# Selective scan: residual add moved into PSUM with a ScalarE write-back, and row-norm statistics finished on GpSimd

A Trainium2 kernel in raw Bass, reviewed for correctness before it was run.

## The reference

~~~python
import numpy as np
import jax
import jax.numpy as jnp
def _softmax(x, axis=-1):
    return jax.nn.softmax(x, axis=axis)
def _gelu(x):
    return jax.nn.gelu(x, approximate=True)
def _silu(x):
    return jax.nn.silu(x)
def _sigmoid(x):
    return jax.nn.sigmoid(x)
def _layernorm(x, axis=-1, eps=1e-05):
    m = jnp.mean(x, axis=axis, keepdims=True)
    v = jnp.var(x, axis=axis, keepdims=True)
    return (x - m) / jnp.sqrt(v + eps)
def _scatter_add(tgt, idx, src, axis=0):
    return tgt.at[idx].add(src)
def _segment_sum(src, seg, n):
    return jax.ops.segment_sum(src, seg, n)
kernel_name = 'mk_macaron_d2_jaxref_r8_441be5'
def setup_inputs(seed: int=0):
    np.random.seed(seed)
    _w = jnp.asarray
    def _L0_attn_setup():
        import jax, jax.numpy as jnp
        import numpy as np
        DIM = 128
        HEADS = 16
        THS = 0.5
        C = float(np.e) * float(np.sqrt(1.0 / DIM))
        def _pm_c(key, shape):
            return jnp.where(jax.random.bernoulli(key, 0.5, shape), C, -C).astype(jnp.float32)
        key = jax.random.key(seed)
        ks = jax.random.split(key, 7)
        b, n = (2, 256)
        return {'x': jax.random.normal(ks[0], (b, n, DIM), jnp.float32), 'qkv_weight': _pm_c(ks[1], (3 * DIM, DIM)), 'qkv_weight_mask': jax.random.normal(ks[2], (3 * DIM, DIM), jnp.float32), 'out_weight': _pm_c(ks[3], (DIM, DIM)), 'out_weight_mask': jax.random.normal(ks[4], (DIM, DIM), jnp.float32), 'out_bias': _pm_c(ks[5], (DIM,)), 'out_bias_mask': jax.random.normal(ks[6], (DIM,), jnp.float32)}
    _L0_attn_in = _L0_attn_setup()
    def _L0_ffn_setup():
        import jax, jax.numpy as jnp
        import numpy as np
        E = 8
        D = 128
        DO = 128
        R = 64
        H = 32
        B, T = (8, 256)
        key = jax.random.key(seed)
        ks = jax.random.split(key, 12)
        s = lambda k, shape, fan: jax.random.normal(k, shape, jnp.float32) / np.sqrt(fan)
        return {'x': jax.random.normal(ks[0], (B, T, D), jnp.float32), 'W_base': s(ks[1], (D, DO), D), 'b_base': jnp.zeros((DO,), jnp.float32), 'Wd1': s(ks[2], (E, D, H), D), 'bd1': jnp.zeros((E, H), jnp.float32), 'Wd2': s(ks[3], (E, H, D), H), 'bd2': jnp.zeros((E, D), jnp.float32), 'Wa_down': s(ks[4], (E, D, R), D), 'ba_down': jnp.zeros((E, R), jnp.float32), 'Wa_up': s(ks[5], (E, R, DO), R), 'ba_up': jnp.zeros((E, DO), jnp.float32)}
    _L0_ffn_in = _L0_ffn_setup()
    def _L1_attn_setup():
        import jax, jax.numpy as jnp
        import numpy as np
        from jax import lax
        B, L, D, N, DT_RANK = (2, 256, 128, 16, 64)
        def _scan_op(l, r):
            g_l, h_l = l
            g_r, h_r = r
            return (g_l * g_r, g_r * h_l + h_r)
        key = jax.random.key(seed)
        ks = jax.random.split(key, 8)
        x = jax.random.normal(ks[0], (B, L, D), dtype=jnp.float32)
        conv_kernel = jax.random.normal(ks[1], (3, 1, D), dtype=jnp.float32) * (1.0 / np.sqrt(3.0))
        A_log = jnp.log(jnp.repeat(jnp.arange(1, N + 1, dtype=jnp.float32)[None, :], D, axis=0))
        W_bc = jax.random.normal(ks[2], (D, 2 * N), dtype=jnp.float32) * (1.0 / np.sqrt(D))
        b_bc = jnp.zeros((2 * N,), dtype=jnp.float32)
        Dcoeff = jnp.ones((D,), dtype=jnp.float32)
        W_dt = jax.random.normal(ks[3], (D, DT_RANK), dtype=jnp.float32) * (1.0 / np.sqrt(D))
        b_dt = jnp.zeros((DT_RANK,), dtype=jnp.float32)
        W_dtp = jax.random.normal(ks[4], (DT_RANK, D), dtype=jnp.float32) * (1.0 / np.sqrt(DT_RANK))
        u01 = jax.random.uniform(ks[5], (D,), dtype=jnp.float32, minval=0.001, maxval=0.1)
        b_dtp = u01 + jnp.log(1.0 - jnp.exp(-u01))
        return {'x': x, 'conv_kernel': conv_kernel, 'A_log': A_log, 'W_bc': W_bc, 'b_bc': b_bc, 'Dcoeff': Dcoeff, 'W_dt': W_dt, 'b_dt': b_dt, 'W_dtp': W_dtp, 'b_dtp': b_dtp}
    _L1_attn_in = _L1_attn_setup()
    def _L1_ffn_setup():
        import jax, jax.numpy as jnp
        import numpy as np
        H = 128
        I = 4 * H
        E = 8
        K = 2
        B, S = (2, 128)
        STD = 0.02 / np.sqrt(H)
        key = jax.random.key(seed)
        ks = jax.random.split(key, 8)
        x = jax.random.normal(ks[0], (B, S, H), dtype=jnp.float32)
        gate_w = jax.random.normal(ks[1], (H, E), dtype=jnp.float32) * STD
        bias = jnp.zeros((E,), dtype=jnp.float32)
        up_w = jax.random.normal(ks[2], (E, H, I), dtype=jnp.float32) * STD
        up_b = jnp.zeros((E, I), dtype=jnp.float32)
        down_w = jax.random.normal(ks[3], (E, I, H), dtype=jnp.float32) * STD
        down_b = jnp.zeros((E, H), dtype=jnp.float32)
        sw_up = jax.random.normal(ks[4], (H, I), dtype=jnp.float32) * STD
        sb_up = jnp.zeros((I,), dtype=jnp.float32)
        sw_down = jax.random.normal(ks[5], (I, H), dtype=jnp.float32) * STD
        sb_down = jnp.zeros((H,), dtype=jnp.float32)
        return {'x': x, 'gate_w': gate_w, 'bias': bias, 'up_w': up_w, 'up_b': up_b, 'down_w': down_w, 'down_b': down_b, 'sw_up': sw_up, 'sb_up': sb_up, 'sw_down': sw_down, 'sb_down': sb_down}
    _L1_ffn_in = _L1_ffn_setup()
    _d = {'L0_attn_x': _L0_attn_in['x'], 'L0_attn_qkv_weight': _L0_attn_in['qkv_weight'], 'L0_attn_qkv_weight_mask': _L0_attn_in['qkv_weight_mask'], 'L0_attn_out_weight': _L0_attn_in['out_weight'], 'L0_attn_out_weight_mask': _L0_attn_in['out_weight_mask'], 'L0_attn_out_bias': _L0_attn_in['out_bias'], 'L0_attn_out_bias_mask': _L0_attn_in['out_bias_mask'], 'L0_ffn_W_base': _L0_ffn_in['W_base'], 'L0_ffn_b_base': _L0_ffn_in['b_base'], 'L0_ffn_Wd1': _L0_ffn_in['Wd1'], 'L0_ffn_bd1': _L0_ffn_in['bd1'], 'L0_ffn_Wd2': _L0_ffn_in['Wd2'], 'L0_ffn_bd2': _L0_ffn_in['bd2'], 'L0_ffn_Wa_down': _L0_ffn_in['Wa_down'], 'L0_ffn_ba_down': _L0_ffn_in['ba_down'], 'L0_ffn_Wa_up': _L0_ffn_in['Wa_up'], 'L0_ffn_ba_up': _L0_ffn_in['ba_up'], 'L1_attn_conv_kernel': _L1_attn_in['conv_kernel'], 'L1_attn_A_log': _L1_attn_in['A_log'], 'L1_attn_W_bc': _L1_attn_in['W_bc'], 'L1_attn_b_bc': _L1_attn_in['b_bc'], 'L1_attn_Dcoeff': _L1_attn_in['Dcoeff'], 'L1_attn_W_dt': _L1_attn_in['W_dt'], 'L1_attn_b_dt': _L1_attn_in['b_dt'], 'L1_attn_W_dtp': _L1_attn_in['W_dtp'], 'L1_attn_b_dtp': _L1_attn_in['b_dtp'], 'L1_ffn_gate_w': _L1_ffn_in['gate_w'], 'L1_ffn_bias': _L1_ffn_in['bias'], 'L1_ffn_up_w': _L1_ffn_in['up_w'], 'L1_ffn_up_b': _L1_ffn_in['up_b'], 'L1_ffn_down_w': _L1_ffn_in['down_w'], 'L1_ffn_down_b': _L1_ffn_in['down_b'], 'L1_ffn_sw_up': _L1_ffn_in['sw_up'], 'L1_ffn_sb_up': _L1_ffn_in['sb_up'], 'L1_ffn_sw_down': _L1_ffn_in['sw_down'], 'L1_ffn_sb_down': _L1_ffn_in['sb_down']}
    _x0 = _d['L0_attn_x']
    _d['L0_attn_x'] = jax.random.normal(jax.random.fold_in(jax.random.key(seed), 1), (8, 512, 128), dtype=_x0.dtype)
    del _x0
    return _d
def reference(L0_attn_x, L0_attn_qkv_weight, L0_attn_qkv_weight_mask, L0_attn_out_weight, L0_attn_out_weight_mask, L0_attn_out_bias, L0_attn_out_bias_mask, L0_ffn_W_base, L0_ffn_b_base, L0_ffn_Wd1, L0_ffn_bd1, L0_ffn_Wd2, L0_ffn_bd2, L0_ffn_Wa_down, L0_ffn_ba_down, L0_ffn_Wa_up, L0_ffn_ba_up, L1_attn_conv_kernel, L1_attn_A_log, L1_attn_W_bc, L1_attn_b_bc, L1_attn_Dcoeff, L1_attn_W_dt, L1_attn_b_dt, L1_attn_W_dtp, L1_attn_b_dtp, L1_ffn_gate_w, L1_ffn_bias, L1_ffn_up_w, L1_ffn_up_b, L1_ffn_down_w, L1_ffn_down_b, L1_ffn_sw_up, L1_ffn_sb_up, L1_ffn_sw_down, L1_ffn_sb_down):
    def _L0_attn_ref(x, qkv_weight, qkv_weight_mask, out_weight, out_weight_mask, out_bias, out_bias_mask):
        import jax, jax.numpy as jnp
        import numpy as np
        DIM = 128
        HEADS = 16
        THS = 0.5
        C = float(np.e) * float(np.sqrt(1.0 / DIM))
        def _pm_c(key, shape):
            return jnp.where(jax.random.bernoulli(key, 0.5, shape), C, -C).astype(jnp.float32)
        b, n, _ = x.shape
        h, d = (HEADS, DIM // HEADS)
        dt = x.dtype
        g_qkv = (jax.nn.sigmoid(qkv_weight_mask) > THS).astype(dt)
        qkv = jnp.einsum('bnk,ok->bno', x, g_qkv * qkv_weight)
        qkv = qkv.reshape(b, n, 3, h, d)
        q, k, v = (jnp.transpose(qkv[:, :, i], (0, 2, 1, 3)) for i in range(3))
        scale = DIM ** (-0.5)
        dots = jnp.einsum('bhid,bhjd->bhij', q, k) * scale
        attn = jax.nn.softmax(dots, axis=-1)
        out = jnp.einsum('bhij,bhjd->bhid', attn, v)
        out = jnp.transpose(out, (0, 2, 1, 3)).reshape(b, n, h * d)
        g_w = (jax.nn.sigmoid(out_weight_mask) > THS).astype(dt)
        g_b = (jax.nn.sigmoid(out_bias_mask) > THS).astype(dt)
        out = jnp.einsum('bnk,ok->bno', out, g_w * out_weight) + g_b * out_bias
        return out
    def _L0_ffn_ref(x, W_base, b_base, Wd1, bd1, Wd2, bd2, Wa_down, ba_down, Wa_up, ba_up):
        import jax, jax.numpy as jnp
        import numpy as np
        E = 8
        D = 128
        DO = 128
        R = 64
        H = 32
        B, T = (8, 256)
        base = jnp.einsum('btd,do->bto', x, W_base) + b_base
        h = jax.nn.relu(jnp.einsum('btd,edh->ebth', x, Wd1) + bd1[:, None, None, :])
        recon = jnp.einsum('ebth,ehd->ebtd', h, Wd2) + bd2[:, None, None, :]
        losses = jnp.mean((recon - x[None]) ** 2, axis=(2, 3))
        idx = jnp.argmin(losses, axis=0)
        a = jax.nn.relu(jnp.einsum('btd,bdr->btr', x, Wa_down[idx]) + ba_down[idx][:, None, :])
        adapter_out = jnp.einsum('btr,bro->bto', a, Wa_up[idx]) + ba_up[idx][:, None, :]
        return base + adapter_out
    def _L1_attn_ref(x, conv_kernel, A_log, W_bc, b_bc, Dcoeff, W_dt, b_dt, W_dtp, b_dtp):
        import jax, jax.numpy as jnp
        import numpy as np
        from jax import lax
        B, L, D, N, DT_RANK = (2, 256, 128, 16, 64)
        def _scan_op(l, r):
            g_l, h_l = l
            g_r, h_r = r
            return (g_l * g_r, g_r * h_l + h_r)
        u = lax.conv_general_dilated(x, conv_kernel, window_strides=(1,), padding='SAME', dimension_numbers=('NWC', 'WIO', 'NWC'), feature_group_count=D)
        u = jax.nn.silu(u)
        Acoeff = -jnp.exp(A_log)
        BC = u @ W_bc + b_bc
        Bcoeff, Ccoeff = jnp.split(BC, 2, axis=-1)
        dt = (u @ W_dt + b_dt) @ W_dtp + b_dtp
        dt = jnp.log1p(jnp.exp(dt))
        alpha = jnp.exp(jnp.einsum('dn,bld->bldn', Acoeff, dt))
        beta = jnp.einsum('bln,bld,bld->bldn', Bcoeff, x, dt)
        _, hs = lax.associative_scan(_scan_op, (alpha, beta), axis=1)
        y = jnp.einsum('bln,bldn->bld', Ccoeff, hs)
        y = y + x * Dcoeff[None, None, :]
        return y
    def _L1_ffn_ref(x, gate_w, bias, up_w, up_b, down_w, down_b, sw_up, sb_up, sw_down, sb_down):
        import jax, jax.numpy as jnp
        import numpy as np
        H = 128
        I = 4 * H
        E = 8
        K = 2
        B, S = (2, 128)
        STD = 0.02 / np.sqrt(H)
        b, s, h = x.shape
        xf = x.reshape(-1, h)
        T = xf.shape[0]
        scores = jax.nn.sigmoid(xf @ gate_w + bias)
        top_scores, top_idx = jax.lax.top_k(scores, K)
        top_scores = top_scores / (jnp.sum(top_scores, axis=-1, keepdims=True) + 1e-06)
        w = jnp.zeros((T, E), dtype=xf.dtype).at[jnp.arange(T)[:, None], top_idx].add(top_scores)
        up = jnp.einsum('th,ehi->tei', xf, up_w) + up_b
        hact = jax.nn.gelu(up, approximate=False)
        eo = jnp.einsum('tei,eih->teh', hact, down_w) + down_b
        combined = jnp.einsum('teh,te->th', eo * 0.1, w)
        shared = (jax.nn.gelu(xf @ sw_up + sb_up, approximate=False) @ sw_down + sb_down) * 0.1
        out = (shared + combined).reshape(b, s, h)
        out = out / (jnp.max(jnp.abs(out), axis=-1, keepdims=True) + 1e-06)
        return out
    x = L0_attn_x
    x = x + 0.5 * _L0_ffn_ref(_layernorm(x, axis=-1), L0_ffn_W_base, L0_ffn_b_base, L0_ffn_Wd1, L0_ffn_bd1, L0_ffn_Wd2, L0_ffn_bd2, L0_ffn_Wa_down, L0_ffn_ba_down, L0_ffn_Wa_up, L0_ffn_ba_up)
    x = x + _L0_attn_ref(_layernorm(x, axis=-1), L0_attn_qkv_weight, L0_attn_qkv_weight_mask, L0_attn_out_weight, L0_attn_out_weight_mask, L0_attn_out_bias, L0_attn_out_bias_mask)
    x = x + 0.5 * _L0_ffn_ref(_layernorm(x, axis=-1), L0_ffn_W_base, L0_ffn_b_base, L0_ffn_Wd1, L0_ffn_bd1, L0_ffn_Wd2, L0_ffn_bd2, L0_ffn_Wa_down, L0_ffn_ba_down, L0_ffn_Wa_up, L0_ffn_ba_up)
    x = x + 0.5 * _L1_ffn_ref(_layernorm(x, axis=-1), L1_ffn_gate_w, L1_ffn_bias, L1_ffn_up_w, L1_ffn_up_b, L1_ffn_down_w, L1_ffn_down_b, L1_ffn_sw_up, L1_ffn_sb_up, L1_ffn_sw_down, L1_ffn_sb_down)
    x = x + _L1_attn_ref(_layernorm(x, axis=-1), L1_attn_conv_kernel, L1_attn_A_log, L1_attn_W_bc, L1_attn_b_bc, L1_attn_Dcoeff, L1_attn_W_dt, L1_attn_b_dt, L1_attn_W_dtp, L1_attn_b_dtp)
    x = x + 0.5 * _L1_ffn_ref(_layernorm(x, axis=-1), L1_ffn_gate_w, L1_ffn_bias, L1_ffn_up_w, L1_ffn_up_b, L1_ffn_down_w, L1_ffn_down_b, L1_ffn_sw_up, L1_ffn_sb_up, L1_ffn_sw_down, L1_ffn_sb_down)
    return x
_drawn_inputs = setup_inputs
def setup_inputs(seed=0):
    import zlib
    import numpy as np
    out = dict(_drawn_inputs(seed))
    spreads = {'L0_ffn_b_base': (0.0, 0.1),
     'L0_ffn_bd1': (0.0, 0.1),
     'L0_ffn_bd2': (0.0, 0.1),
     'L0_ffn_ba_down': (0.0, 0.1),
     'L0_ffn_ba_up': (0.0, 0.1),
     'L1_attn_b_bc': (0.0, 0.322),
     'L1_attn_Dcoeff': (1.0, 0.2),
     'L1_attn_b_dt': (0.0, 0.8),
     'L1_ffn_bias': (0.0, 0.1),
     'L1_ffn_up_b': (0.0, 0.8),
     'L1_ffn_down_b': (0.0, 0.1),
     'L1_ffn_sb_up': (0.0, 0.8),
     'L1_ffn_sb_down': (0.0, 0.1)}
    factors = {'L1_ffn_up_w': 25.652, 'L1_ffn_down_w': 8.0, 'L1_ffn_sw_up': 8.0, 'L1_ffn_sw_down': 8.0}
    for name, (base, spread) in spreads.items():
        noise = np.random.default_rng([zlib.crc32(name.encode()), seed]).standard_normal(out[name].shape)
        drawn = base * np.exp(spread * noise) if base else spread * noise
        out[name] = jnp.asarray(drawn.astype(out[name].dtype))
    for name, factor in factors.items():
        out[name] = (out[name] * factor).astype(out[name].dtype)
    return out
~~~

## The kernel before

This version passed the check below.

Parts that the change does not touch are left out, as marked.

~~~python
from collections import namedtuple
from contextlib import ExitStack
import concourse.bass as bass
from concourse import mybir
ALU = mybir.AluOpType
ACT = mybir.ActivationFunctionType
AX = mybir.AxisListType
F32 = mybir.dt.float32
BF16 = mybir.dt.bfloat16
P = 128
NB, L, D = 8, 512, 128
NC = L // P
EPS = 1e-5
def record(**named):
    return namedtuple("Record", named)(**named)
def over_sequences(eng, step):
    step(0, None, 0)
    with eng.Fori(0, NB // 2 - 1) as i:
        step(2 * i + 1, 2 * i, 1)
        step(2 * i + 2, 2 * i + 1, 0)
    step(NB - 1, NB - 2, 1)
    step(None, NB - 1, 0)
# ... lines 23 to 78 left out
def take_scale(pool, g, t, b):
# ... lines 80 to 94 left out
    pool.tensor_tensor(g.rstd[:, b, :], var, g.neghalf[:, b, :], ALU.pow).then_inc(t.small, 1)
    pool.wait_ge(t.small, n + 8)
    pool.tensor_tensor(total, total, g.rstd[:, b, :], ALU.mult).then_inc(t.product, 1)
    pool.wait_ge(t.product, b + 1)
    pool.tensor_scalar(total, total, -0.5, None, ALU.mult).then_inc(t.shifted, 1)
def scale_rows(act, g, t, b, out):
    act.wait_ge(t.shifted, b + 1)
    for c in range(NC):
        last = act.activation(out[:, c, 0:D], g.X[:, b, c, :], ACT.Identity, bias=t.shift[:, b, c:c + 1],
# ... lines 104 to 112 left out
HALF = E0 // 2
WSEL = R0 + D + 1
BIAS_ROWS = 96
LOSSCOL = D + 1 + H0
S_AT = 384
XT_RING = 3
def adapter_weights(block, ctx, nc, g, w, ins, sem):
# ... lines 120 to 127 left out
    w2 = ctx.enter_context(nc.sbuf_tensor("aw_w2", [P, 2, D], F32))
    w2T = ctx.enter_context(nc.sbuf_tensor("aw_w2T", [P, 2, P], F32))
    block_mask = ctx.enter_context(nc.sbuf_tensor("aw_block", [P, HALF, H0], F32))
    own = ctx.enter_context(nc.sbuf_tensor("aw_own", [P, 2, HALF, H0], F32))
    base_row = ctx.enter_context(nc.sbuf_tensor("aw_base", [1, D], F32))
    base_at = ctx.enter_context(nc.sbuf_tensor("aw_base_at", [R0 + 1, D], F32))
    junk = ctx.enter_context(nc.sbuf_tensor("aw_junk", [P, E0], F32))
    bd1 = ctx.enter_context(nc.sbuf_tensor("aw_bd1", [BIAS_ROWS, E0 * H0], F32))
    bd1_rest = ctx.enter_context(nc.sbuf_tensor("aw_bd1_rest", [64, E0 * H0], F32))
    pT = ctx.enter_context(nc.psum_tensor("aw_pT", [P, 2, 512], F32))
    pW = ctx.enter_context(nc.psum_tensor("aw_pW", [P, 2, 512], F32))
    pB = ctx.enter_context(nc.psum_tensor("aw_pB", [P, 2, 512], F32))
# ... lines 140 to 192 left out
    def _(dve):
# ... lines 194 to 197 left out
        dve.wait_ge(bp, 1)
        dve.tensor_tensor(bd1_rest[:, :], bd1[0:64, :], w.bd1_parts[0:64, :], ALU.subtract).then_inc(bp, 1)
        dve.wait_ge(bp, 2)
        dve.tensor_copy(w.bd1_parts[0:64, :], bd1_rest[:, :]).then_inc(bp, 1)
# ... lines 202 to 221 left out
def adapter_ffn(nc, g, w, sem, tag, rows=None, lead=None, ins=None, ahead=None, experts=None, places=None):
# ... lines 223 to 226 left out
    with ExitStack() as ctx:
        def sb(name, shape):
            return ctx.enter_context(nc.sbuf_tensor(f"{tag}_{name}", shape, F32))
        def ps(name, shape):
            return ctx.enter_context(nc.psum_tensor(f"{tag}_{name}", shape, F32))
# ... lines 232 to 289 left out
        def _(pe):
# ... lines 291 to 312 left out
            def step(new, old, par):
# ... lines 314 to 348 left out
                if old is not None:
                    pe.wait_ge(s.a_ready, old + 1)
                    pe.wait_ge(s.y_free, old + 1)
                    for c in range(NC):
                        pe.matmul(pY[:, c, :], xT[old % XT_RING][:, c * P:(c + 1) * P], w.wbase[:, :],
                                  start=True, stop=False)
                        last = pe.matmul(pY[:, c, :], aT[1 - par][:, c * P:(c + 1) * P],
                                         picked[1 - par][0:R0 + 1, R0:R0 + D], start=False, stop=True)
                    last.then_inc(s.y_done, 1)
                if new is not None:
                    pe.wait_ge(s.score_ready, new + 1)
# ... lines 360 to 368 left out
        def _(act):
# ... lines 370 to 375 left out
            def step(new, old, par):
# ... lines 377 to 391 left out
                if has_next(new, 1):
                    if new > 1:
                        act.wait_ge(s.y_done, new - 1)
                    copy_transposed(new + 1, 1 - par)
                if rows is not None and new is not None and new > 2:
# ... lines 397 to 403 left out
            def store_rows(b):
                act.wait_ge(rows.s.xT_done, b + 1)
                act.copy(rows.xT_all[:, b, :], pR_flat).then_inc(rows.s.xT_ready, 1)
            def take_logits(b):
                act.wait_ge(rows.s.logit_done, b + 1)
# ... lines 409 to 419 left out
        def _(dve):
            score_chain = Chain(dve, s.score, 3)
            pick_chain = Chain(dve, s.pick, 3 + E0 - 1)
            def norm(b, par):
                normalise(dve, g, b, hx[par][:, :, x_cols], s.rstd).then_inc(s.xn_ready, 1)
            def step(new, old, par):
                if new is not None:
# ... lines 427 to 462 left out
                if old is not None:
                    dve.wait_ge(s.y_done, old + 1)
                    x = g.X[:, old]
                    dve.scalar_tensor_tensor(out=x, in0=pY[:, :, :], scalar=0.5, in1=x, op0=ALU.mult, op1=ALU.add
                                             ).then_inc(s.y_free, 1)
                    last = take_stats(dve, g, old, s.y_free, old + 2)
                    if behind is not None:
                        last.then_inc(behind.t.stats, 1)
            dve.sem_inc(s.y_free, 1)
            take_variance(dve, g, s.var)
# ... lines 473 to 476 left out
NH, DH = 16, D // 16
GROUPS, GH = 4, 4
PAIRS = NH // 2
SCALE = float(D) ** -0.5
Q_PARTS = (0, 0, 0, 1, 1, 2)
K_PARTS = (0, 1, 2, 0, 1, 0)
STACK = len(Q_PARTS) * DH
LOAD_COUNT = 16 * 4
VW = 32
def attention_weights(block, ctx, nc, g, w, ins, sem):
# ... lines 487 to 490 left out
    def sb(name, shape):
        return ctx.enter_context(nc.sbuf_tensor(name, shape, F32))
    wt, mask, masked = sb("tw_w", [P, 4, D]), sb("tw_m", [P, 4, D]), sb("tw_masked_w", [P, 4, D])
    bias, bias_mask = sb("tw_b", [P, D]), sb("tw_bm", [P, D])
    pT = ctx.enter_context(nc.psum_tensor("tw_pT", [P, 4, P], F32))
# ... lines 496 to 520 left out
ORDER = (1, 3, 0, 2)
MS_ROWS = 3 * GH * NC
Z_PLAN = [("max1", "seq", 1, "end"), ("out3", "prev", 2, "end"), ("v", "next", 3, "mid"), ("oT", "prev", 4, "mid"),
# ... lines 524 to 526 left out
Z_HEAD = [("xT", 0), ("q", 0), ("k", 0), ("v", 0), ("max0", 0), ("xT", 1), ("q", 1), ("k", 1)]
RING_BANKS = 3
# ... lines 529 to 555 left out
HEAD_AHEAD = 4
def attention_inputs(nc, ctx, sem):
    def sb(name, shape, dt=F32):
        return ctx.enter_context(nc.sbuf_tensor(f"at_{name}", shape, dt))
# ... lines 560 to 565 left out
    q_dram = nc.dram_tensor("q_stack", (NH, DH, len(Q_PARTS), L), BF16, kind="Internal").ap()
    k_dram = nc.dram_tensor("k_stack", (NH, DH, len(K_PARTS), L), BF16, kind="Internal").ap()
# ... lines 568 to 589 left out
def split_q(pool, a, seq):
    pool.wait_ge(a.s.q_ready, seq + 1)
    if not isinstance(seq, int) or seq > 0:
        pool.wait_ge(a.s.q_out, 48 * seq)
    split(pool, a, Chain(pool, a.s.q_step, 3), seq, a.q32[:, :], a.qr[:, :], lambda i: a.qs[:, i, :]).then_inc(a.s.q_split, 1)
def split_k(pool, a, seq):
    pool.wait_ge(a.s.k_ready, seq + 1)
    if not isinstance(seq, int) or seq > 0:
        pool.wait_ge(a.s.k_out, 48 * seq)
    split(pool, a, Chain(pool, a.s.k_step, 3), seq, a.k32[:, :], a.kr[:, :], lambda i: a.ks[:, i, :]).then_inc(a.s.k_split, 1)
def spread_values(pool, a, seq, group):
    pool.wait_ge(a.s.v_ready, seq + 1)
# ... lines 602 to 661 left out
def attention_lead_act(act, a, bank, k):
# ... lines 663 to 665 left out
    if k == 0:
        act.copy(a.xT[:, :], flat).then_inc(a.s.xT_ready, 1)
    if k == 1:
        act.copy(a.q32[:, :], flat).then_inc(a.s.q_ready, 1)
    if k == 2:
        act.copy(a.k32[:, :], flat).then_inc(a.s.k_ready, 1)
    if k == 3:
        act.copy(a.vt[:, :, :], bank[:, :, :]).then_inc(a.s.v_ready, 1)
def attention(nc, g, w, a, sem, places):
    s, load_in, m_in = a.s, a.load_in, a.m_in
    xn, xT, q32, k32, qs, ks, qr, kr, qq, kk, vt, va = (
        a.xn, a.xT, a.q32, a.k32, a.qs, a.ks, a.qr, a.kr, a.qq, a.kk, a.vt, a.va)
    M_COUNT = 16 * GH
    with ExitStack() as ctx:
        def sb(name, shape, dt=F32):
            return ctx.enter_context(nc.sbuf_tensor(f"at_{name}", shape, dt))
        def ps(name, shape):
            return ctx.enter_context(nc.psum_tensor(f"at_{name}", shape, F32))
# ... lines 684 to 713 left out
        def _(pool):
# ... lines 715 to 727 left out
            def iteration(prev, seq, nxt):
# ... lines 729 to 738 left out
                if nxt is not None:
# ... lines 740 to 744 left out
                    if follows(nxt):
                        split_k(pool, a, nxt + 1)
            pool.wait_ge(s.var, 3)
            for seqs, n in ((slice(1, 2), 2), (slice(2, NB), NB - 2)):
                pool.tensor_tensor(g.rstd[:, seqs, :], g.ln_u[:, seqs, :], g.neghalf[:, seqs, :], ALU.pow
                                   ).then_inc(s.rstd, n)
            add_bias(0)
            split_max(0, 0)
# ... lines 753 to 905 left out
        def _(act):
            def z_event(event, seq, number, bank):
                z, z3 = ring[bank], ring3[bank]
                if event == "xT":
                    act.wait_ge(s.z_done, number + 1)
                    act.copy(xT[:, :], z[:, :]).then_inc(s.xT_ready, 1)
                elif event in ("q", "k"):
                    whole, split, ready = (q32, s.q_split, s.q_ready) if event == "q" else (k32, s.k_split, s.k_ready)
                    if not isinstance(seq, int) or seq > 0:
                        act.wait_ge(split, seq)
                    act.wait_ge(s.z_done, number + 1)
                    act.copy(whole[:, :], z[:, :]).then_inc(ready, 1)
                elif event == "v":
                    if not isinstance(seq, int) or seq > 0:
                        act.wait_ge(s.va_in, GROUPS * seq)
                    act.wait_ge(s.z_done, number + 1)
                    act.copy(vt[:, :, :], z3).then_inc(s.v_ready, 1)
                elif event.startswith("max"):
                    group = int(event[3])
# ... lines 925 to 928 left out
                    act.wait_ge(s.z_done, number + 1)
                    act.copy(ms[group % 2][:, :], z[0:MS_ROWS, 0:P]).then_inc(s.ms_ready, 1)
                elif event == "oT":
                    act.wait_ge(s.z_done, number + 1)
                    act.copy(oT[:, :], z[:, :]).then_inc(s.oT_ready, 1)
            def take_output(seq, group):
                act.wait_ge(s.pv_done, 16 * seq + 4 * group + 4)
                act.copy(os[:, :], po[:, :]).then_inc(s.o_free, 1)
            def exponentials(seq, slot, j, bank):
                act.wait_ge(s.st_done, 64 * seq + 4 * slot + j + 1)
# ... lines 939 to 961 left out
        def _(dve):
            def z_event(event, seq, number, bank):
# ... lines 964 to 975 left out
                elif event == "y":
                    dve.wait_ge(s.z_done, number + 1)
                    dve.wait_ge(s.x_biased, seq + 1)
                    x = g.X[:, seq]
                    dve.tensor_tensor(x, z3, x, ALU.add).then_inc(s.x_done, 1)
            def row_max(mseq, pair, half, parity):
                n = max_number(mseq, pair, half, parity)
# ... lines 983 to 989 left out
            def norm(seq):
                if not isinstance(seq, int) or seq > 0:
                    dve.wait_ge(s.xT_ready, seq)
                normalise(dve, g, seq, xn[:, :, :], s.rstd).then_inc(s.xn_ready, 1)
            def iteration(prev, seq, nxt):
                at = ring_plan(prev, seq, nxt)
# ... lines 996 to 1017 left out
NI = I1 // P
NT = NB * NC
RANK_AT = 1
LOADS = 16 * 4
BIG = 3.0e38
COMBINE = 0.1
HALVES = 2
HS, HT = NB // HALVES, NT // HALVES
ROW = D + 2
ID, WEIGHT = D, D + 1
PAIR_ROWS = 2 * NB * L
HB = (2 * HT * P + E1 * (P - 1)) // P
TB = HALVES * HB
X_BUFS, Y_BUFS, T_BUFS, U_BUFS = 8, 12, 3, 6
FINISH_AT, PIECES = 8, 5
Y_LOAD_AT = {11: (0, 1), 18: (2,), 23: (3,)}
LEAD_AT = {14: 3, 19: 4, 22: 5, 25: 6, 28: 7, 36: 8, 38: 9}
SILU_AT = 23
SHIFT_AT = {12: 0, 17: 1}
LEAD_POOL_AT = {30: (0, 1), 31: (2,), 32: (3,), 33: (4, 5), 37: (6, 7), 38: (8,)}
def dispatch_rows(nc, sb, sem):
    return record(
        empty=sb("empty_row", [P, ROW]), filled=sem("rows_filled"), made=sem("empty_made"),
        sorted=[nc.dram_tensor(f"sorted_rows{i}", (TB * P, ROW), F32, kind="Internal").ap() for i in range(2)],
        pairs=[nc.dram_tensor(f"pair_rows{i}", (PAIR_ROWS, D), F32, kind="Internal").ap() for i in range(2)])
# ... lines 1043 to 1060 left out
MADE = 12
# ... lines 1062 to 1067 left out
BIAS_LOADS = 16 * (1 + E1)
EXPERT_LOADS = 16 * E1
def make_moe_constants(pool, v):
    small = dict(allow_small_or_imprecise_dtypes=True)
    pool.iota(v.ramp[:, :], pattern=[[-1, E1]], base=E1, channel_multiplier=0, **small).then_inc(v.made, 1)
    pool.iota(v.steps[:, :], pattern=[[P, HT]], base=0, channel_multiplier=0, **small).then_inc(v.made, 1)
    pool.iota(v.blocks[:, :], pattern=[[1, HB]], base=0, channel_multiplier=0, **small).then_inc(v.made, 1)
    pool.iota(v.base[:, :, :], pattern=[[HB * P, HALVES], [0, E1]], base=0, channel_multiplier=0, **small
              ).then_inc(v.made, 1)
    pool.iota(v.ids[:, :], pattern=[[L, NB], [1, NC]], base=0, channel_multiplier=NC, **small).then_inc(v.made, 1)
    pool.memset(v.below[:, :], 1.0).then_inc(v.made, 1)
    pool.memset(v.in_half[:, :, :], 1.0).then_inc(v.made, 1)
# ... lines 1080 to 1087 left out
def moe_tiles(nc, ctx, sem, tag):
    def sb(name, shape):
        return ctx.enter_context(nc.sbuf_tensor(f"{tag}_{name}", shape, F32))
# ... lines 1091 to 1114 left out
def moe_ffn(nc, g, v, m, ins, dram, sem, tag, ahead=None, lead=None, spare=None, out=None):
# ... lines 1116 to 1123 left out
    with ExitStack() as ctx:
        def sb(name, shape, dt=F32):
            return ctx.enter_context(nc.sbuf_tensor(f"{tag}_{name}", shape, dt))
        def ps(name, shape):
            return ctx.enter_context(nc.psum_tensor(f"{tag}_{name}", shape, F32))
        GE = HALVES * E1
# ... lines 1130 to 1165 left out
        def _(sp):
# ... lines 1167 to 1202 left out
            def store(b):
                sp.wait_ge(s.x_done, b + 1)
                sp.dma_start(out[b].rearrange("(c p) d -> p c d", p=P), g.X[:, b]).then_inc(s.x_out, 16)
            if out is not None:
# ... lines 1207 to 1262 left out
        def _(act):
# ... lines 1264 to 1270 left out
            def take_turned(j):
                act.wait_ge(s.turned, j + 1)
                if j >= T_BUFS:
                    act.wait_ge(s.bup_done, j - T_BUFS + 1)
                act.copy(xT[j % T_BUFS], pU[2 + j % 2][:, 0:P]).then_inc(s.xT_taken, 1)
            def gelus(j, e):
                if j >= T_BUFS:
# ... lines 1278 to 1283 left out
            for t in range(NB + 1):
                if t < NB:
                    shared_gelus(t)
                if t > 0:
                    act.wait_ge(s.down_done, t)
                    act.copy(acc[:, (t - 1) * NC:t * NC, :], pD[(t - 1) % 2][:, :, :]).then_inc(s.shared_acc, 1)
            act.wait_ge(s.list_ready, 1)
            take_turned(0)
# ... lines 1292 to 1303 left out
        def _(dve):
# ... lines 1305 to 1375 left out
            def finish(b, piece):
# ... lines 1377 to 1391 left out
                if piece == 3:
                    for c in range(NC):
                        x = g.X[:, b, c, :]
                        last = dve.scalar_tensor_tensor(out=x, in0=acc[:, b * NC + c, :],
                                                        scalar=most[:, b * NC + c:b * NC + c + 1], in1=x,
                                                        op0=ALU.mult, op1=ALU.add)
                    last.then_inc(s.x_done, 1)
                if piece == 4 and out is None:
                    last = take_stats(dve, g, b, s.x_done, b + 1)
                    if lead is not None and b < 2:
                        last.then_inc(lead.stats, 1)
                        dve.wait_ge(lead.stats, b + 1)
                        take_variance(dve, g, lead.var, slice(b, b + 1), 3 * b)
            dve.wait_ge(v.loaded, BIAS_LOADS)
# ... lines 1406 to 1429 left out
        def _(pe):
# ... lines 1431 to 1457 left out
            def turn(j):
                pe.wait_ge(xb_in[j % X_BUFS], 16 * (j // X_BUFS + 1))
                if j > 1:
                    pe.wait_ge(s.xT_taken, j - 1)
                pe.transpose(pU[2 + j % 2][:, 0:P], xb[:, j % X_BUFS, 0:D], g.identf[:, :]).then_inc(s.turned, 1)
            def block_up(j):
                pe.wait_ge(up_in[j % U_BUFS], 16 * (j // U_BUFS + 1))
# ... lines 1465 to 1498 left out
NS = 16
RT = 64
DG = P // NS
ROUNDS = 4
TILES = 4
A_RING = 2
X_RING = 3
DT_RING = 6
B_RING = 4
HC_RING = 8
LOW = 64
X_SEQS = 3
PARTS = 3
# ... lines 1512 to 1520 left out
SCAN_LOADS = 9
# ... lines 1522 to 1535 left out
def make_scan_constants(pool, g, q):
    pool.memset(q.spread32[:, :, :, :], 0.0).then_inc(q.made, 1)
    pool.memset(q.pick_bc[:, :, :, :], 0.0).then_inc(q.made, 1)
    pool.memset(q.total[:, :], 1.0).then_inc(q.made, 1)
    pool.wait_ge(q.made, 3)
    made = 3
# ... lines 1542 to 1563 left out
    for k in range(3):
        pool.tensor_scalar(q.diag_k[:, k, :], g.identf[:, :], q.kT[:, k:k + 1], None, ALU.mult)
    pool.tensor_scalar(q.diag_d[:, :], g.identf[:, :], q.dcoef[:, :], None, ALU.mult).then_inc(q.made, 1)
def scan_inputs(nc, ctx, sem, tag):
    def sb(name, shape, dt=F32):
        return ctx.enter_context(nc.sbuf_tensor(f"{tag}_{name}", shape, dt))
    return record(
# ... lines 1571 to 1577 left out
        dt_dram=nc.dram_tensor(f"{tag}_dt_rows", (2, D, L), F32, kind="Internal").ap(),
# ... lines 1579 to 1584 left out
def scan_banks(nc, ctx, tiles, tag):
    zx, zy = (ctx.enter_context(nc.psum_tensor(f"{tag}_{n}", [P, L], F32)) for n in ("zx", "zy"))
    return record(zx=zx, zy=zy, **tiles._asdict())
def zero_columns(pool, s):
    for i in range(X_SEQS):
        last = pool.memset(s.xT[i][:, :], 0.0)
    last.then_inc(s.zeros_made, 1)
def take_shift(pool, g, s, seqs, n):
    pool.wait_ge(s.var, 3 * min(n, 2) + 3)
    pool.tensor_tensor(g.rstd[:, seqs, :], g.ln_u[:, seqs, :], g.neghalf[:, seqs, :], ALU.pow).then_inc(s.rstd, 1)
    pool.wait_ge(s.rstd, n + 1)
    pool.tensor_tensor(s.shift[:, seqs, :], g.mean[:, seqs, :], g.rstd[:, seqs, :], ALU.mult).then_inc(s.product, 1)
    pool.wait_ge(s.product, n + 1)
    pool.tensor_scalar(s.shift[:, seqs, :], s.shift[:, seqs, :], -1.0, None, ALU.mult).then_inc(s.shifted, 1)
def write_dt(sp, s, b):
    sp.wait_ge(s.dt_ready, b + 1)
# ... lines 1601 to 1608 left out
def inputs_pool(pool, s, b, n):
# ... lines 1610 to 1624 left out
    if n == 6:
        pool.wait_ge(s.high, b + 1)
        pool.tensor_tensor(s.rest[:, :], s.xdt[:, :], s.parts[:, 0, :], ALU.subtract).then_inc(s.rested, 1)
    if n == 8:
        pool.wait_ge(s.mid, b + 1)
        pool.tensor_tensor(s.parts[:, 2, :], s.rest[:, :], s.parts[:, 1, :], ALU.subtract).then_inc(s.split, 1)
def transpose_x(pe, g, s, b):
    pe.wait_ge(s.xn_ready, b + 1)
# ... lines 1633 to 1643 left out
def spread_b(pe, q, s, b):
    if b > 1:
        pe.wait_ge(s.x_done, b - 1)
    pe.wait_ge(s.e_dt, b + 1)
    pe.matmul(s.zy[:, :], q.pick_bc[:, 0, :, :].rearrange("r d n -> r (d n)"), s.bc[:, :],
# ... lines 1649 to 1653 left out
def project(pe, q, s, b):
# ... lines 1655 to 1657 left out
    pe.matmul(s.zy[0:2 * NS, :], q.w_bc[:, :], s.us[:, :], start=True, stop=True)
    pe.matmul(s.zy[LOW:P, :], q.w_dt[:, :], s.us[:, :], start=True, stop=True).then_inc(s.bc_done, 1)
def lift(pe, q, s, b):
    pe.wait_ge(s.bc_ready, b + 1)
    pe.matmul(s.zy[:, :], q.w_dtp[LOW:P, :], s.dt1[LOW:P, :], start=True, stop=True).then_inc(s.lin_done, 1)
def silu(dve, s, b):
    dve.wait_ge(s.inv_ready, b + 1)
    dve.tensor_tensor(s.us[:, :], s.zx[:, :], s.inv[:, :], ALU.mult).then_inc(s.us_ready, 1)
def scan_norm(act, g, s, b, half):
    if half == 0:
        act.wait_ge(s.shifted, min(b, 3) + 1)
        if b > 0:
            act.wait_ge(s.xT_done, b)
# ... lines 1671 to 1675 left out
def front(act, q, s, b, n):
    if n == 2:
        act.wait_ge(s.xT_done, b + 1)
        if b >= X_SEQS:
            act.wait_ge(s.summed, NS * (b - X_SEQS) + 1)
            act.wait_ge(s.xdt_ready, b - X_SEQS + 1)
        act.copy(s.xT[b % X_SEQS][:, 1:L + 1], s.zx[:, :]).then_inc(s.xT_ready, 1)
    if n == 6:
        act.wait_ge(s.u_done, b + 1)
# ... lines 1685 to 1693 left out
    if n == 12:
        act.wait_ge(s.bc_done, b + 1)
        act.activation(s.dt1[LOW:P, :], s.zy[LOW:P, :], ACT.Identity, bias=q.b_dt[LOW:P, :])
        act.activation(s.bc[:, :], s.zy[0:2 * NS, :], ACT.Identity, bias=q.b_bc[:, :]).then_inc(s.bc_ready, 1)
    if n == 14:
        act.wait_ge(s.lin_done, b + 1)
        if b > 0:
            act.wait_ge(s.nd_ready, b)
        act.activation(s.edt[:, :], s.zy[:, :], ACT.Exp, bias=q.b_dtp[:, :]).then_inc(s.e_dt, 1)
    if n == 15:
        act.wait_ge(s.e_dt, b + 1)
        act.activation(s.w1[:, :], s.edt[:, :], ACT.Identity, bias=1.0).then_inc(s.w_ready, 1)
def back(act, s, b, n):
# ... lines 1707 to 1715 left out
    if n == 5:
        act.wait_ge(s.xdt_ready, b + 1)
        if b > 0:
            act.wait_ge(s.stack_in[(b - 1) % 2], 16 * PARTS * TILES * ((b - 1) // 2 + 1))
        act.copy(s.parts[:, 0, :], s.xdt[:, :]).then_inc(s.high, 1)
    if n == 7:
        act.wait_ge(s.rested, b + 1)
        act.copy(s.parts[:, 1, :], s.rest[:, :]).then_inc(s.mid, 1)
def scan_lead_stores(sp, s):
    write_dt(sp, s, 0)
# ... lines 1726 to 1767 left out
def selective_scan(nc, g, q, lead, m2, v, ins, sem, tag):
# ... lines 1769 to 1771 left out
    with ExitStack() as ctx:
        def sb(name, shape, dt=F32):
            return ctx.enter_context(nc.sbuf_tensor(f"{tag}_{name}", shape, dt))
        def ps(name, shape):
            return ctx.enter_context(nc.psum_tensor(f"{tag}_{name}", shape, F32))
# ... lines 1777 to 1793 left out
        def lot_of(b):
            return b // 2 if b < 6 else b - 3
        def ends_lot(b):
            return lot_of(b) if b is not None and lots[lot_of(b)].stop == b + 1 else None
        def rows_of(old, older):
            if old is not None:
                return (old - 3,) if old > 2 else ()
# ... lines 1801 to 1809 left out
                eng.wait_ge(sem_, m + 1)
        block = ctx.enter_context(nc.Block())
        @block.sync
        def _(sp):
            load_shared(sp, m2, ins)
            def load_dt(b, n):
                if n == 0:
                    sp.wait_ge(s.dt_out, 16 * (b + 1))
                m = NS * b + n
                wait_for(sp, y.alpha, m - DT_RING)
                first = channels(n)
                sp.dma_start(dtb[m % DT_RING][:, :],
                             s.dt_dram[b % 2, first:first + DG, :].unsqueeze(1).broadcast_to([DG, NS, L])
                             ).then_inc(dt_in[m % DT_RING], 16)
            def step(new, old, older):
                for n in range(NS):
                    if n + DT_RING < NS:
                        if old is not None:
                            load_dt(old, n + DT_RING)
                    elif new is not None:
                        load_dt(new, n + DT_RING - NS)
                    if new and n == 4:
                        write_dt(sp, s, new)
                    if new and n in (7, 9, 11):
                        stack_part(sp, s, new, (n - 7) // 2)
            over_steps(step)
        @block.gpsimd
        def _(pool):
            take_shift(pool, g, s, slice(2, 3), 2)
            take_shift(pool, g, s, slice(3, NB), 3)
            def take_row_shift(lot):
                seqs = lots[lot]
                pool.wait_ge(r.var, 3 * lot + 3)
                pool.wait_ge(s.xn_ready, seqs.stop)
                pool.tensor_tensor(g.rstd[:, seqs, :], g.ln_u[:, seqs, :], g.neghalf[:, seqs, :], ALU.pow
                                   ).then_inc(r.rstd, 1)
                pool.wait_ge(r.rstd, lot + 1)
                pool.tensor_tensor(row_shift[:, seqs, :], g.mean[:, seqs, :], g.rstd[:, seqs, :], ALU.mult
                                   ).then_inc(r.product, 1)
                pool.wait_ge(r.product, lot + 1)
                pool.tensor_scalar(row_shift[:, seqs, :], row_shift[:, seqs, :], -1.0, None, ALU.mult
                                   ).then_inc(r.shifted, 1)
            def step(new, old, older):
                for n in range(NS):
                    if n == 12 and ends_lot(older) is not None:
                        take_row_shift(ends_lot(older))
                    if new:
                        inputs_pool(pool, s, new, n)
                    if old is not None:
                        m = NS * old + n
                        if n == 0:
                            pool.wait_ge(s.c_ready, old + 1)
                        wait_for(pool, y.h, m)
                        if m >= HC_RING:
                            pool.wait_ge(s.summed, m - HC_RING + 1)
                        pool.tensor_tensor(hc[m % HC_RING][:, :], h[m % HC_RING][:, :], c_all[old % 2][:, :], ALU.mult
                                           ).then_inc(y.hc, 1)
            over_steps(step)
        @block.tensor
        def _(pe):
            def y_rows(b):
                pe.wait_ge(y.y_taken, b + 1)
                pe.wait_ge(s.e_dt, min(b + 3, NB))
                for c in range(NC):
                    ins = pe.transpose(zy3[:, c, :], yT[:, c * P:(c + 1) * P], g.identf[:, :])
                ins.then_inc(y.y_done, 1)
            def spread_xdt(b, n):
                m = NS * b + n
                if n == 0:
                    pe.wait_ge(s.stack_in[b % 2], 16 * PARTS * TILES * (b // 2 + 1))
                wait_for(pe, y.beta, m - X_RING)
                pe.matmul(pX[m % X_RING][:, :], q.spread[:, n // TILES, :, :].rearrange("c d n -> c (d n)"),
                          s.stack[b % 2][:, n % TILES, :], start=True, stop=True).then_inc(s.xdt_bcast, 1)
            def skip_term(b):
                if b > 0:
                    pe.wait_ge(y.y_taken, b)
                for t in range(TILES):
                    rows = slice(32 * t, 32 * t + 32)
                    pe.matmul(pY[rows, :], q.diag_d[:, rows], s.xT[b % X_SEQS][:, 1:L + 1], start=True, stop=False,
                              skip_group_check=True)
            def add_group(b, n):
                wait_for(pe, y.hc, NS * b + n)
                tile = n % TILES
                first = (ROUNDS - 1 - n // TILES) * DG
                pe.matmul(pY[32 * tile:32 * tile + 32, :], q.total[:, first:first + 32], hc[(NS * b + n) % HC_RING][:, :],
                          start=False, stop=(n // TILES == ROUNDS - 1), skip_group_check=True).then_inc(s.summed, 1)
            def transpose_rows(b):
                pe.wait_ge(r.xn_ready, b + 1)
                pe.wait_ge(s.us_ready, min(b + 6, NB))
                if b > 0:
                    pe.wait_ge(r.logit_taken, b)
                for c in range(NC):
                    ins = pe.transpose(s.zx[:, c * P:(c + 1) * P], v.rows[:, b * NC + c, 0:D], g.identf[:, :])
                ins.then_inc(r.xT_done, 1)
            def row_logits(b):
                pe.wait_ge(r.w_in, 32)
# ... lines 1906 to 1909 left out
                ins.then_inc(r.logit_done, 1)
            def step(new, old, older):
                ahead = following(new)
                for n in range(NS):
# ... lines 1914 to 1948 left out
        def _(act):
# ... lines 1950 to 1954 left out
            def spread(b, n):
                if n == 9:
                    act.wait_ge(s.b_done, b + 1)
                    act.copy(b_all[b % 2][:, :], s.zy[:, :]).then_inc(s.b_ready, 1)
                if n == 10:
                    act.wait_ge(s.c_done, b + 1)
                    act.copy(c_all[b % 2][:, :], s.zy[:, :]).then_inc(s.c_ready, 1)
            def row_norm(b, half):
                if half == 0:
                    act.wait_ge(r.shifted, lot_of(b) + 1)
                for c in (2 * half, 2 * half + 1):
                    last = act.activation(v.rows[:, b * NC + c, 0:D], g.X[:, b, c, :], ACT.Identity, bias=row_shift[:, b, c:c + 1],
                                          scale=g.rstd[:, b, c:c + 1])
                if half:
                    last.then_inc(r.xn_ready, 1)
            def store_rows(b):
                act.wait_ge(r.xT_done, b + 1)
                act.copy(m2.xT_all[:, b, :], s.zx[:, :]).then_inc(r.xT_ready, 1)
            def take_logits(b):
                act.wait_ge(r.logit_done, b + 1)
                act.copy(m2.logit[:, b * NC:(b + 1) * NC, :].rearrange("p c e -> p (c e)"), s.zx[:, 0:NC * E1]).then_inc(r.logit_taken, 1)
            def step(new, old, older):
                ahead = following(new)
                for n in range(NS):
                    if old is not None:
                        m = NS * old + n
                        act.wait_ge(dt_in[m % DT_RING], 16 * (m // DT_RING + 1))
                        wait_for(act, y.h, m - A_RING)
                        column = channels(n) // DG
                        act.activation(pA[m % A_RING][:, :], dtb[m % DT_RING][:, :], ACT.Exp,
                                       scale=a_neg[:, column:column + 1]).then_inc(y.alpha, 1)
                    if new:
                        back(act, s, new, n)
                    if new is not None:
                        spread(new, n)
                    if n == 3 and older is not None:
                        act.wait_ge(s.summed, NS * older + NS)
                        act.copy(yT[:, :], pY[:, :]).then_inc(y.y_taken, 1)
                    if ahead is not None and (new or n > 8):
                        front(act, q, s, ahead, n)
                    if following(ahead) is not None and n in (11, 13):
                        scan_norm(act, g, s, ahead + 1, (n - 11) // 2)
                    for b in rows_of(old, older):
                        if n == row_slot(b, 12) - (0 if old is None else 8):
                            row_norm(b, 0)
                            if old is None:
                                row_norm(b, 1)
                        if n == 5 and old is not None:
                            row_norm(b, 1)
                        if n == row_slot(b, 13):
                            store_rows(b)
                        if n == row_slot(b, 15) - (1 if old is None else 0):
                            take_logits(b)
            over_steps(step)
        @block.vector
        def _(dve):
            take_variance(dve, g, s.var, slice(2, NB), 6)
            def scan(m):
                wait_for(dve, y.beta, m)
                wait_for(dve, y.alpha, m)
                wait_for(dve, y.hc, m - HC_RING)
                dve.tensor_tensor_scan(h[m % HC_RING][:, :], pA[m % A_RING][:, :], beta[m % B_RING][:, :], 0.0,
                                       ALU.mult, ALU.add).then_inc(y.h, 1)
            def step(new, old, older):
                for n in range(NS):
                    if n == 10 and following(new) is not None:
                        silu(dve, s, new + 1)
                    if n == 7 and older is not None:
                        dve.wait_ge(y.y_done, older + 1)
                        dve.tensor_tensor(g.X[:, older, :, :], g.X[:, older, :, :], zy3, ALU.add).then_inc(s.x_done, 1)
                        take_stats(dve, g, older, s.x_done, older + 1).then_inc(r.stats, 1)
                    if n == 9 and ends_lot(older) is not None:
                        lot = ends_lot(older)
                        dve.wait_ge(r.stats, older + 1)
                        take_variance(dve, g, r.var, lots[lot], 3 * lot)
                    if old is not None:
                        m = NS * old + n
                        if n == 0:
                            dve.wait_ge(s.b_ready, old + 1)
                        wait_for(dve, s.xdt_bcast, m)
                        wait_for(dve, y.h, m - B_RING)
                        dve.tensor_tensor(beta[m % B_RING][:, :], pX[m % X_RING][:, :], b_all[old % 2][:, :], ALU.mult
                                          ).then_inc(y.beta, 1)
                        if n:
                            scan(m - 1)
                if old is not None:
                    scan(NS * old + NS - 1)
            over_steps(step)
def macaron(nc, ins, out):
    with ExitStack() as ctx:
        def sb(name, shape, dt=F32):
            return ctx.enter_context(nc.sbuf_tensor(name, shape, dt))
        taken = []
        def sem(name):
            taken.append(nc.alloc_semaphore(name=name))
            return taken[-1]
        taken_once = []
        def sem_once(name):
            taken_once.append(nc.alloc_semaphore(name=name))
            return taken_once[-1]
        g = record(
            X=sb("X", [P, NB, NC, D]), mean=sb("mean", [P, NB, NC]), rstd=sb("rstd", [P, NB, NC]),
            ln_t=sb("ln_t", [P, NB, NC]), ln_u=sb("ln_u", [P, NB, NC]), bn6=sb("bn6", [P, NB, NC, 6]),
            carrier=sb("carrier", [P, NB, 1]), consts_made=sem("consts_made"), identf=sb("identf", [P, P]),
            onesf=sb("onesf", [P, P]), identb=sb("identb", [P, P], BF16), neghalf=sb("neghalf", [P, NB, NC]))
# ... lines 2060 to 2095 left out
_INS = ['L0_attn_x', 'L0_attn_qkv_weight', 'L0_attn_qkv_weight_mask', 'L0_attn_out_weight', 'L0_attn_out_weight_mask',
# ... lines 2097 to 2101 left out
_OUTS = [((NB, L, D), 'float32')]
def kernel(**inputs):
# ... lines 2104 to 2109 left out
    for name in _INS:
        a = _np.ascontiguousarray(inputs[name])
        arrays[f"in_{name}_dram"] = a
        ins[name] = nc.dram_tensor(f"in_{name}_dram", a.shape, _mybir.dt.from_np(a.dtype), kind="ExternalInput").ap()
    shape, dtype = _OUTS[0]
    out = nc.dram_tensor("out_0_dram", shape, _mybir.dt.from_np(_np.dtype(dtype)), kind="ExternalOutput").ap()
# ... lines 2116 to 2119 left out
~~~

## The change

The change takes work off VectorE in the scan block. The scan output is turned with identity matmuls into `zy`, the residual `g.X` is added there by one more accumulating identity matmul, and ScalarE copies the finished sum back to `g.X`. VectorE then only takes the statistics, and GpSimd derives variance, scale and shift for each lot straight from `bn6`, in the style of `take_scale`.

~~~diff
--- before.py
+++ after.py
@@ -1836,24 +1836,34 @@
         @block.gpsimd
         def _(pool):
             take_shift(pool, g, s, slice(2, 3), 2)
             take_shift(pool, g, s, slice(3, NB), 3)
-            def take_row_shift(lot):
-                seqs = lots[lot]
-                pool.wait_ge(r.var, 3 * lot + 3)
+            def take_row_scale(lot):
+                t, seqs, n = m2.t, lots[lot], 8 * lot
+                even, odd = (lambda k: g.bn6[:, seqs, :, k]), (lambda k: g.bn6[:, seqs, :, 3 + k])
+                square, var, total = g.ln_t[:, seqs, :], g.ln_u[:, seqs, :], row_shift[:, seqs, :]
+                pool.wait_ge(r.stats, seqs.stop)
                 pool.wait_ge(s.xn_ready, seqs.stop)
-                pool.tensor_tensor(g.rstd[:, seqs, :], g.ln_u[:, seqs, :], g.neghalf[:, seqs, :], ALU.pow
-                                   ).then_inc(r.rstd, 1)
-                pool.wait_ge(r.rstd, lot + 1)
-                pool.tensor_tensor(row_shift[:, seqs, :], g.mean[:, seqs, :], g.rstd[:, seqs, :], ALU.mult
-                                   ).then_inc(r.product, 1)
+                pool.tensor_tensor(square, even(1), odd(1), ALU.subtract).then_inc(t.small, 1)
+                pool.tensor_tensor(var, even(2), odd(2), ALU.add).then_inc(t.small, 1)
+                pool.tensor_tensor(total, even(1), odd(1), ALU.add).then_inc(t.small, 1)
+                pool.wait_ge(t.small, n + 3)
+                pool.tensor_tensor(square, square, square, ALU.mult).then_inc(t.small, 1)
+                pool.tensor_scalar(var, var, 1.0 / D, EPS, ALU.mult, ALU.add).then_inc(t.small, 1)
+                pool.wait_ge(t.small, n + 5)
+                pool.tensor_scalar(square, square, 0.25, None, ALU.mult).then_inc(t.small, 1)
+                pool.wait_ge(t.small, n + 6)
+                pool.tensor_tensor(var, var, square, ALU.add).then_inc(t.small, 1)
+                pool.wait_ge(t.small, n + 7)
+                pool.tensor_tensor(g.rstd[:, seqs, :], var, g.neghalf[:, seqs, :], ALU.pow).then_inc(t.small, 1)
+                pool.wait_ge(t.small, n + 8)
+                pool.tensor_tensor(total, total, g.rstd[:, seqs, :], ALU.mult).then_inc(r.product, 1)
                 pool.wait_ge(r.product, lot + 1)
-                pool.tensor_scalar(row_shift[:, seqs, :], row_shift[:, seqs, :], -1.0, None, ALU.mult
-                                   ).then_inc(r.shifted, 1)
+                pool.tensor_scalar(total, total, -0.5, None, ALU.mult).then_inc(r.shifted, 1)
             def step(new, old, older):
                 for n in range(NS):
                     if n == 12 and ends_lot(older) is not None:
-                        take_row_shift(ends_lot(older))
+                        take_row_scale(ends_lot(older))
                     if new:
                         inputs_pool(pool, s, new, n)
                     if old is not None:
                         m = NS * old + n
@@ -1870,10 +1880,12 @@
             def y_rows(b):
                 pe.wait_ge(y.y_taken, b + 1)
                 pe.wait_ge(s.e_dt, min(b + 3, NB))
                 for c in range(NC):
-                    ins = pe.transpose(zy3[:, c, :], yT[:, c * P:(c + 1) * P], g.identf[:, :])
-                ins.then_inc(y.y_done, 1)
+                    pe.matmul(zy3[:, c, :], yT[:, c * P:(c + 1) * P], g.identf[:, :], start=(c == 0), stop=False,
+                              skip_group_check=True)
+                pe.matmul(s.zy[:, :], g.identf[:, :], g.X[:, b, :, :].rearrange("p c d -> p (c d)"), start=False, stop=True,
+                          skip_group_check=True).then_inc(y.y_done, 1)
             def spread_xdt(b, n):
                 m = NS * b + n
                 if n == 0:
                     pe.wait_ge(s.stack_in[b % 2], 16 * PARTS * TILES * (b // 2 + 1))
@@ -1989,8 +2001,11 @@
                         spread(new, n)
                     if n == 3 and older is not None:
                         act.wait_ge(s.summed, NS * older + NS)
                         act.copy(yT[:, :], pY[:, :]).then_inc(y.y_taken, 1)
+                    if n == 5 and older is not None:
+                        act.wait_ge(y.y_done, older + 1)
+                        act.copy(g.X[:, older, :, :].rearrange("p c d -> p (c d)"), s.zy[:, :]).then_inc(s.x_done, 1)
                     if ahead is not None and (new or n > 8):
                         front(act, q, s, ahead, n)
                     if following(ahead) is not None and n in (11, 13):
                         scan_norm(act, g, s, ahead + 1, (n - 11) // 2)
@@ -2019,15 +2034,9 @@
                 for n in range(NS):
                     if n == 10 and following(new) is not None:
                         silu(dve, s, new + 1)
                     if n == 7 and older is not None:
-                        dve.wait_ge(y.y_done, older + 1)
-                        dve.tensor_tensor(g.X[:, older, :, :], g.X[:, older, :, :], zy3, ALU.add).then_inc(s.x_done, 1)
                         take_stats(dve, g, older, s.x_done, older + 1).then_inc(r.stats, 1)
-                    if n == 9 and ends_lot(older) is not None:
-                        lot = ends_lot(older)
-                        dve.wait_ge(r.stats, older + 1)
-                        take_variance(dve, g, r.var, lots[lot], 3 * lot)
                     if old is not None:
                         m = NS * old + n
                         if n == 0:
                             dve.wait_ge(s.b_ready, old + 1)
~~~

## The check

The check is the build for the chip, then a run in the instruction-level simulator with its race detector on. The run must end, and the outputs must be finite and agree with the reference within bounds. The ways it can end:

A. it passes
B. a data race: two accesses to the same memory (SBUF, PSUM or DRAM) that nothing orders, a PSUM bank conflict among them
C. a semaphore race: a wait that different increments can meet, or an increment or clear that is not ordered with a wait and can change what the wait sees
D. deadlock or hang: instructions wait on each other for ever, whether the build finds the cycle, the simulator stops, or the run times out
E. NaN or inf turns up in an output or on the way
F. wrong values: finite, but they differ from the reference by more than the check allows
G. a read of memory that was never written or still holds another tile's data, or an access out of bounds
H. the build refuses the kernel: no space, an operand or instruction that the hardware rules do not allow, or a check of the builder such as low-precision accumulation
I. the chip stops the program with an error

## The review, before the run

**Accumulation in `zy`.** `zy` is `[P, L]` F32, which is 2 KiB per partition, exactly one bank. The four turning matmuls use `start=(c == 0)`. By the Trainium skill's PSUM page, the first one clears the written bits of the whole bank on all four quadrants. Columns 128 to 511 therefore overwrite at c = 1..3, and the 512-wide residual matmul finds every bit set and adds. `start=True` on each c would have wiped the earlier columns' bits; the code avoids that. `yT_chunk.T @ I` and `I.T @ X` both give `[token, (c d)]`, the layout the old add used. All operands are fp32, like `skip_term`.

**Writers and readers of `zy`.**
- Before `y_rows(b)`, the last reader is the `edt` exponential, covered by `pe.wait_ge(s.e_dt, min(b + 3, NB))`.
- For b = 6 it is the `c_all` copy, which precedes the `yT` copy on ScalarE and so is covered by `y_taken`.
- For b = 7 it is the new write-back of sequence 6. That also precedes the `yT` copy whose `y_taken` reaches 8.
- After `y_rows`, ScalarE waits `y.y_done, older + 1`, raised by the last matmul.
- The next PE write is `spread_b(new)`. It waits `s.x_done >= new - 1 = older + 1`, now raised by the copy that frees the bank.

**`g.X`.** PE reads `g.X[:, b]`, and ScalarE overwrites it only after `y_done`. `take_stats(..., s.x_done, older + 1)` is given the semaphore and count to wait on; its body is not shown. `row_norm` follows through `r.stats`, then Pool, then `r.shifted`. `scan_norm` of that sequence ran earlier on ScalarE, and `transpose_x` waited for its `xn_ready` on PE before `y_done` could rise. `x_done` still rises once per sequence, eight in all.

**Pool statistics.** `t.small` rises 3 + 2 + 1 + 1 + 1 = 8 per lot, matching `n = 8 * lot` and the waits n+3, n+5, n+6, n+7, n+8. `r.stats` reaches 2, 4, 6, 7, 8 at the ends of the five lots, which equals `seqs.stop`. `r.product` and `r.shifted` rise once per lot.

`ln_t` and `ln_u` were last written by the opening `take_variance`, or for sequences 0 and 1 by the `take_variance` calls in `moe_ffn`. Pool has already waited for `s.var` 9 in `take_shift`, and that function's own reads are closed by its later waits. `g.rstd` is protected by the retained `s.xn_ready` wait. `bn6` slices of different sequences are disjoint.

**Numerics.** The variance is (M2e + M2o)/128 + eps + 0.25(me − mo)². The shift is (me + mo)·rstd·(−0.5). Both are right if `bn6` holds mean and count times variance, which the visible end of `take_scale` supports.

**Deadlock.** ScalarE can now block at n = 5. By then it has issued alpha(5).
- The old code blocked VectorE at n = 7, before scan(6) and beta(7). So nothing PE does ahead of `y_rows` in a step with `old` can need more than scan(5), and alpha(5) is enough for that.
- `back(new, 5)` stands before the copy and waits for `xdt_ready`. The `n == 6` step reads `xdt`, so Pool should produce it no later than about slot 5. By then it needs at most h(4), and `summed` counts from groups PE issued long before.
- VectorE at n = 7 waits on ScalarE's slot 5, which depends on nothing later from VectorE.
- Pool at n = 12 waits on statistics from slot 7, earlier than the removed `r.var`.

**Least trusted.** The first place is the last step (`old` None, `older` 7). Several rows share that step, and the PE slots of `y_rows`, `transpose_rows` and `row_logits` are not shown. A row operation placed before `y_rows(7)` that needs ScalarE past slot 5 would close a cycle. `y_taken` comes at slot 3, so this looks unlikely.

The second place is `m2.t`, whose definition is not shown. It has to exist and `small` has to start at 0. `behind.t.stats` in the adapter suggests `moe_tiles` gives every MoE record its own `t`.

**Chances.** A 0.80, B 0.04, C 0.02, D 0.06, E 0.01, F 0.03, G 0.01, H 0.02, I 0.01.

Forecast: A

## The result

The version passed the check. It also gave the right result on a Trainium2 chip.

## Which parts matter

Each of these was run through the same check:

- the change without its part at lines 1874 to 1875 (from `ins = pe.transpose(zy3[:, c, :], yT[:, c * P:(c + 1) * P], g.identf[:,`) of the kernel before: gave wrong values ("output 0 (8, 512, 128): relative error 5.912e-01 (under 2e-2 is asked for); farthest at (3, 137, 5): 6.2842488288879395 for 15.80603313446045")
- the change without its part at lines 2023 to 2029 (from `dve.wait_ge(y.y_done, older + 1)`) of the kernel before: failed with a data race ("PsumBankConflict: PSUM bank conflict (core 0): Activation READ(ss_zy) and the earlier DVE READ(ss_zy) both use PSUM bank 1, partitions 0-31, and nothing orders them: the earlier instruction is DVE instruction #1415 and engine Activation is only synchronized with DVE instructions through #1410. Two engines may not access one 2048-byte PSUM bank within the same 32-partition quadrant at the same time, reads included and whether or not their bytes overlap (here partitions 0-127 on DVE and 0-127 on Activation): the bank is one single-ported RAM per partition ")

## Why

The version passed the whole check and gave the right result on a Trainium2 chip. Two runs with a part left out show that the PE part and the VectorE part are both needed beside the new ScalarE write-back.

**The sum in `zy`.** `zy` is `[P, L]` F32, so each partition holds one 2 KiB bank. The four turning matmuls use `start=(c == 0)`. The Trainium skill's page on PSUM says that a starting matmul clears the written bits of the whole bank in the quadrants it writes. The first one clears them once, the chunks c = 1..3 then overwrite their own columns, and the 512-column residual matmul finds every bit set and adds. With `start=True` on every chunk, the bits of chunks 0 to 2 would be clear at the end. The residual would then overwrite the scan output there (not run).

The run that kept the old `pe.transpose` loop shows that the residual matmul carries the addition. `zy` then holds the scan output alone, ScalarE copies that over `g.X`, and the old `x` is lost. The check gave a relative error of 5.912e-01, with 6.28 where 15.81 was expected at the farthest element.

**One reader of the finished sum.** ScalarE waits with `act.wait_ge(y.y_done, older + 1)`, raised by the last matmul into the bank. The run that kept the VectorE part had two readers released by the same `y_done`. It failed with a bank conflict between an Activation READ and a DVE READ of `ss_zy`. That `x_done` would also rise twice per sequence in that version follows from its code; the run stopped on the bank conflict.

**Reuse of the bank.** `spread_b` is the next writer and waits `pe.wait_ge(s.x_done, b - 1)`. With b = new, that count is older + 1. The new `act.copy(...)` raises it when the bank has been read, so the old wait still protects the bank. For the last sequence, `y_rows` waits `y_taken`. ScalarE raises it with a copy that follows the previous write-back in its own program.

**`g.X` in place.** PE reads `g.X[:, b]` in the matmul that raises `y_done`, and ScalarE overwrites it only after that count. The statistics follow through `take_stats(dve, g, older, s.x_done, older + 1)`. A write-back that waited only for `y_taken` could overwrite `x` before the residual matmul had read it (not run).

**Statistics on GpSimd.** `t.small` rises 3 + 2 + 1 + 1 + 1 = 8 times per lot, which matches `n = 8 * lot`. With lots of 2, 2, 2, 1 and 1 sequences, `pool.wait_ge(r.stats, seqs.stop)` waits for 2, 4, 6, 7 and 8, and `r.stats` rises once per sequence. The shift is (me + mo)·rstd·(−0.5), which is −mean·rstd. The variance takes 0.25·(me − mo)² beside (M2e + M2o)/128 and eps. A per-lot offset other than 8 would let later lots pass their waits early or never (not run).

**Progress.** In ScalarE's code the `yT` copy at n == 3 stands before the new wait at n == 5. PE's `y_rows` first waits for `y_taken`, raised by that copy, and then raises `y_done`. ScalarE at n == 5 therefore waits for a PE step whose input it has already supplied. VectorE at n == 7 waits behind ScalarE's slot 5.

**Not settled.** No run isolates the GpSimd statistics or moves the new ScalarE wait. The PE slot order lies in lines left out, so the full absence of a cycle rests on the passing run. How much rounding the residual picks up on its way through the PE is not shown beyond the bound.

## On a chip

The skill's page on PSUM says that wrong use of the written bits raises no error on the chip and that two engines in one bank and quadrant do raise one, so the accumulation group and the handover of `zy` are the places to watch there. The check looks for the bank conflict, as the run that kept the VectorE part shows, and the version also gave the right result on a Trainium2 chip; nothing shown compares timing or bit-exactness.

## The review in hindsight

The forecast of A was right. The deciding step was the count of `start=(c == 0)` against a one-bank `zy`, followed by the check that `spread_b`'s existing wait on `x_done` is now fed by the copy that frees the bank. The run without the PE part bears out that the residual matmul is what adds `x`. The run without the VectorE part bears out that two engines may not read the finished bank with nothing ordering them.

The review correctly named the unshown PE slots and `m2.t` as the places it could not close, and gave them small chances. Its deadlock argument leans on "Pool should produce it no later than about slot 5", an estimate about lines left out; the pass supports it without proving the slot. It did not remark that leaving VectorE's add in place would have put two unordered readers on one bank, although both waits name `y_done`. That would have strengthened its argument on `zy`.

## What to carry to other kernels

When an addition moves from VectorE into a PSUM accumulation, check that no matmul issues a start in the same bank and quadrant between a column's first term and its last, and that the added term, which comes last here, is issued without a start. Remove the old consumer together with adding the new one: two engines released by one semaphore, with nothing else ordering them, can conflict on the bank even if both only read. Then follow the semaphore that used to free the bank and confirm that the new last reader raises it, once per trip.
